# A change to a kernel

A Trainium2 kernel in raw Bass. Each change is traced through the code before it is run; then its result is given, and at the end why.

## The inputs

The reference program's inputs, by name, type and shape:

~~~text
x: float32 [1250, 512]
src: int32 [41250]
dst: int32 [41250]
L0_gnn_W: float32 [3, 512, 512]
L0_gnn_b: float32 [3, 512]
L0_ffn_Wa: float32 [3, 160, 160]
L0_ffn_ba: float32 [3, 160]
L0_ffn_Ws: float32 [3, 160, 160]
L0_ffn_bs: float32 [3, 160]
L1_gnn_W_l: float32 [512, 512]
L1_gnn_b_l: float32 [512]
L1_gnn_W_r: float32 [512, 512]
L1_gnn_gamma: float32 [512]
L1_gnn_beta: float32 [512]
L1_ffn_gate_w: float32 [512, 16]
L1_ffn_gate_b: float32 [16]
L1_ffn_shared_w1: float32 [512, 768]
L1_ffn_shared_b1: float32 [768]
L1_ffn_shared_w2: float32 [384, 512]
L1_ffn_shared_b2: float32 [512]
L1_ffn_shared_act: float32 [5]
L1_ffn_expert_w1: float32 [16, 512, 768]
L1_ffn_expert_b1: float32 [16, 768]
L1_ffn_expert_w2: float32 [16, 384, 512]
L1_ffn_expert_b2: float32 [16, 512]
L1_ffn_expert_act: float32 [16, 5]
~~~

## The kernel

This version passes the check below. Parts that the changes do not touch are left out, as marked.

~~~python
from contextlib import ExitStack
import concourse.bass as bass
from concourse import mybir
ALU = mybir.AluOpType
ACT = mybir.ActivationFunctionType
AX = mybir.AxisListType
F32 = mybir.dt.float32
F16 = mybir.dt.float16
F32R = mybir.dt.float32r
I32 = mybir.dt.int32
N = 1250
D = 512
E = 41250
NP = 125
NT = N // NP
FT = D // 128
# ... lines 17 to 46 left out
FFN_W = W1C + 3 * W2C + 3 * 4 + 4
IN1 = 108
OUT0, OUT1 = 128, 161
POS = 2
ROWS = POS * N
RC = 500
NRC = ROWS // RC
MAGIC = 12582912.0
NEXP = 16
TOPK = 2
INTER = 384
H2 = 2 * INTER
BS = 128
NB = 36
O_W2 = FT * H2
O_B1 = O_W2 + (INTER // 128) * D
WBUF = O_B1 + H2
EARLY = NT
NWB = 5
FREE = 3
PAIRS = ((0, 1), (2, 3), (5, 6))
NU = 9
KC = 81
# ... lines 70 to 76 stand in the diff
        def sb(name, shape, dt=F32):
            return ctx.enter_context(nc.sbuf_tensor(name, shape, dt))
        def sem(name):
            return ctx.enter_context(nc.semaphore(name))
        PS = ctx.enter_context(nc.psum_tensor("PS", [128, 8, 512], F32))
        ROWB = NT * D * 4
        WB_BYTES = FT * D * 4
        CTB = (NT * CW * 4 + 31) // 32 * 32
        BASE = (nc.sbuf_base + 31) // 32 * 32
        BIASB = LAYERS * D * 4
        nc.alloc_sbuf_tensor("arena", [128, (BASE - nc.sbuf_base + 6 * ROWB + CTB + 2 * WB_BYTES + BIASB) // 4], F32)
        def at(name, offset, shape, dt=F32):
            return nc.alloc_sbuf_tensor_at(name, shape, dt, offset=BASE + offset)
        R_X, R_XN, R_YH, R_YL, R_ZH, R_ZL, R_CT = [k * ROWB for k in range(7)]
        R_WH = R_CT + CTB
        R_WL = R_WH + WB_BYTES
        R_BIAS = R_WL + WB_BYTES
        X = at("X", R_X, [128, NT, D])
        XN = at("XN", R_XN, [128, NT, D])
        WNEXT = at("WNEXT", R_XN, [128, 2, FT, D])
        val = at("val", R_XN + 2 * WB_BYTES, [128, 2, D])
        CTR = at("CTR", R_CT, [128, NT, CW], F32R)
        CT = at("CT", R_CT, [128, NT, CW])
        XHAT = at("XHAT", R_ZL, [128, NT, D])
        YH = at("YH", R_YH, [128, NT, D], F32R)
        YL = at("YL", R_YL, [128, NT, D], F32R)
# ... lines 103 to 107 left out
        ht = at("HT", R_XN, [128, FT, N])
        h1h = at("H1H", R_ZH, [GU + 1, 2, 3, RC], F32R)
        h1l = [at("H1L0", R_ZL + 14400, [GU + 1, 3, RC], F32R), at("H1L1", R_BIAS, [GU + 1, 3, RC], F32R)]
        h2h = at("H2H", R_YL, [GU, 2, 3, RC], F32R)
        h2l = [at("H2L0", R_YL + 2 * 3 * RC * 4, [GU, 3, RC], F32R), at("H2L1", R_ZH + 2 * 3 * RC * 4, [GU, 3, RC], F32R)]
        ft = at("FTT", R_ZL, [FK3, ROWS], F32R)
        FS = at("FS", R_ZL + ROWB // 2, [128, 1040])
        FFNR = at("FFNR", R_YH, [128, FFN_W])
        ffn_at = [R_YH + (FFN_W * 4 + 31) // 32 * 32]
        def ffn_part(name, words, dt=F32R):
            t = at(name, ffn_at[0], [128, words], dt)
            ffn_at[0] += (words * 4 + 31) // 32 * 32
            assert ffn_at[0] <= R_YL
# ... lines 121 to 123 left out
        w2l = at("W2L", R_YL - 3 * W2C * 4, [128, 3 * W2C], F32R)[:, :].rearrange("p (k n) -> p k n", k=3)
        w3s = at("W3S", R_YL + 20480 - 96, [128, 3 * 8], F32R)[:, :].rearrange("p (k n) -> p k n", k=3)
        fmask = at("FMASK", R_YL + 20480 - 128, [128, 3])
        y3 = [at("Y30", R_YL + 18016, [8, RC]), at("Y31", ffn_at[0], [8, RC])]
        assert ROWS * 4 <= ROWB // 2 and FT * N * 4 <= ROWB
        f32 = lambda m: m.bitcast(F32)
        ET = at("ET", R_YH, [128, 2 * NT * D])
        XT = at("XTF", R_ZH, [128, NT * D])
        XTH = at("XTH", R_ZH, [128, FT, N], F32R)
        XTL = at("XTL", R_YH, [128, FT, N], F32R)
        YF = at("YF", R_YH, [128, NT * D])
        RT = at("RT", R_YL, [128, NT * D])
        QX = at("QX", R_XN, [128, NT * D])
        WB = at("WB", R_ZH, [128, NWB * WBUF])
        S_TEMP = R_ZH + WBUF * 4
        S_W1, S_W2 = R_CT, R_CT + 2 * FT * H2 * 4
        S_T = S_W2 + 2 * (INTER // 128) * D * 4
        SR1, SL1 = at("SR1", S_W1, [128, FT, H2]), at("SL1", S_W1, [128, FT, H2], F32R)
        SH1 = at("SH1", S_W1 + FT * H2 * 4, [128, FT, H2], F32R)
# ... lines 143 to 149 left out
        assert R_ZH + NWB * WBUF * 4 <= R_BIAS
# ... lines 151 to 194 left out
        CWT = at("CWT", R_XN, [128, N], F32R)
# ... lines 196 to 232 left out
        xtp_ready, xt_hi, xt_lo = sem("xtp_ready"), sem("xt_hi"), sem("xt_lo")
        b2_clear, b2_hi, b2_ready = sem("b2_clear"), sem("b2_hi"), sem("b2_ready")
        sw1_hi, sw2_hi, gw_hi = sem("sw1_hi"), sem("sw2_hi"), sem("gw_hi")
        sw1_ready, sw2_ready, gw_ready, sc_ready = sem("sw1_ready"), sem("sw2_ready"), sem("gw_ready"), sem("sc_ready")
        su_ready, sg_clip, su_clip = sem("su_ready"), sem("sg_clip"), sem("su_clip")
        s_sig, s_up, s_gs, s_t = sem("s_sig"), sem("s_up"), sem("s_gs"), sem("s_t")
        th_ready, tl_ready = sem("th_ready"), sem("tl_ready")
        cwt_hi, cwt_lo, cw_clear = sem("cwt_hi"), sem("cwt_lo"), sem("cw_clear")
        sxt_ps, sxt_hi, sxt_ready = sem("sxt_ps"), sem("sxt_hi"), sem("sxt_ready")
        minus_ready = sem("minus_ready")
        mean_ps, mean_f32 = sem("mean_ps"), sem("mean_f32")
        mean_hi, mean_ready = sem("mean_hi"), sem("mean_ready")
        hr_ps, hr_ready = sem("hr_ps"), sem("hr_ready")
        hp_ready, h_ready = sem("hp_ready"), sem("h_ready")
        hstat, hsd, hscale, hn_ready = sem("hstat"), sem("hsd"), sem("hscale"), sem("hn_ready")
        back_ready, back_read = sem("back_ready"), sem("back_read")
        xn_stored = sem("xn_stored")
        logit_ready, zmax_ready, exp_ready = sem("logit_ready"), sem("zmax_ready"), sem("exp_ready")
        sel_ready, rank_ready = sem("sel_ready"), sem("rank_ready")
        slots_ready, table_ps, tables_ready = sem("slots_ready"), sem("table_ps"), sem("tables_ready")
        sp_ready, sp_exp, sp_one, sp_ln = sem("sp_ready"), sem("sp_exp"), sem("sp_one"), sem("sp_ln")
        gathered = [sem("gathered0"), sem("gathered1")]
# ... lines 255 to 261 stand in the diff
        tt_ps, tt_ready, y_done, yo_ready = sem("tt_ps"), sem("tt_ready"), sem("y_done"), sem("yo_ready")
        dest_ready, scattered = sem("dest_ready"), sem("scattered")
        zeroed = sem("zeroed")
        z_added = sem("z_added")
        cw_ps = sem("cw_ps")
        out_stored = sem("out_stored")
        xn_dram = nc.dram_tensor("xn_dram", [N, D], F32, kind="Internal")
        w1f = FFNR[0:FK3, 0:W1C]
        w2f = FFNR[0:GU + 1, W1C:W1C + 3 * W2C].rearrange("p (k n) -> p k n", k=3)
        w3f = FFNR[0:GU, W1C + 3 * W2C:FFN_W - 4].rearrange("p (k n) -> p k n", k=3)
        b3f = FFNR[0:NP, FFN_W - 4:FFN_W].rearrange("p (n c) -> p n c", n=2)
        wj = sb("wj", [128, NEXP])
        cj = sb("cj", [128, NEXP])
        fk = FS[:, 0:NT * 64].rearrange("p (t g j) -> p t g j", t=NT, g=4)
        fm = FS[:, 960:1000].rearrange("p (t g) -> p t g", g=4)
        fg = FS[:, 1000:1040].rearrange("p (t g) -> p t g", g=4)
        feats = FS[:, 0:POS * NT * FK3].rearrange("p (s t k) -> p s t k", s=POS, t=NT)
        msk = sb("msk", [128, 8, NT])
        yv = FS[:, 640:640 + 80].rearrange("p (a t c) -> p a t c", a=2, c=2)
        res = FS[:, 720:720 + 40].rearrange("p (t c) -> p t c", c=2)
        oh2 = FS[:, 800:800 + 160].rearrange("p (t j) -> p t j", j=16)
        sage = sb("sage", [128, 3, FT])
        hst = sb("hst", [128, FT, 3, 6])
        hmv = sb("hmv", [128, FT, 2])
        hs = sb("hs", [128, 4, FT])
        gw = sb("gw", [128, FT, NEXP])
        gb = sb("gb", [NEXP, 1])
        acts = sb("acts", [128, NEXP + 1, 5])
        clampv = sb("clampv", [128, 5, NEXP + 1, 2])
        xg = YF[:, 0:2 * D].rearrange("p (b d) -> p b d", b=2)
        tt = YF[:, 2048:2048 + 2 * INTER].rearrange("p (b i n) -> p b i n", b=2, i=3)
        yo = YF[:, 2816:2816 + 2 * D].rearrange("p (b d) -> p b d", b=2)
        spare = bias[:, :, :].rearrange("p l n -> p (l n)")
        hb = [YF[:, 3840:3840 + H2], spare[:, 0:H2]]
        ss = [YF[:, 3840 + H2:3840 + H2 + INTER], spare[:, H2:H2 + INTER]]
        lgt = spare[0:NEXP, 0:N]
        tb = RT[:, 0:2 * INTER].rearrange("p (b i) -> p b i", b=2)
# ... lines 299 to 309 stand in the diff
            for d in dims:
                n *= d
            v = RT[:, rat[0]:rat[0] + n]
            rat[0] += n
            assert rat[0] <= NT * D, rat[0]
            names = "abcd"[:len(dims)]
            return v if len(dims) == 1 else v.rearrange(
                f"p ({' '.join(names)}) -> p {' '.join(names)}", **{c: d for c, d in zip(names, dims)})
        home = rcarve(NB).bitcast(I32)
        assert rat[0] <= 1024
        pr = rcarve(NT, NEXP)
        q = rcarve(NT, NEXP)
        oh = [rcarve(NT, NEXP), rcarve(NT, NEXP)]
        cum = rcarve(NT + 1, NEXP)
        posn = rcarve(NT, NEXP)
        rsmall = rcarve(10, NT)
        blkc = rcarve(6, NEXP)
        thr = rcarve(NT)
        le = rcarve(NEXP, NEXP)
        prod = rcarve(NEXP, NEXP)
        slotf = rcarve(TOPK, NT)
        slotp = rcarve(3, TOPK * NT)
        wsel = rcarve(TOPK, NT)
# ... lines 333 to 348 left out
        eb_i = sb("eb_i", [1, 4, NB], I32)
# ... lines 350 to 360 left out
        def ending(eng):
            return eng.value_load(eb_i[0:1, 3, 1:2], min_val=SURE - AHEAD, max_val=NB - AHEAD)
        def last_pair(eng):
            return eng.value_load(eb_i[0:1, 3, 0:1], min_val=(SURE + 1) // 2 - 1, max_val=NB // 2 - 1)
        CWT_PARTS = ((0, 4, 7, 0), (4, 6, 5, 0), (6, 10, 6, 0))
# ... lines 366 to 371 left out
        def _(sp):
            sp.dma_start(src_i[0:CHUNK, :], a["src"]).then_inc(load["edges"], 16)
            sp.dma_start(dst_i[0:CHUNK, :], a["dst"]).then_inc(load["edges"], 16)
            sp.dma_start(X[0:NP, :, :], a["x"].rearrange("(t p) d -> p t d", p=NP)).then_inc(load["x"], 16)
# ... lines 376 to 409 left out
            def load_weights(i, k, b):
                e = sp.value_load(eb_i[0:1, 0, bass.ds(b, 1)], min_val=0, max_val=NEXP - 1)
                off = sp.value_load(eb_i[0:1, 1, bass.ds(b, 1)], min_val=0, max_val=(NWB - 1) * WBUF)
                new = sp.value_load(eb_i[0:1, 2, bass.ds(b, 1)], min_val=0, max_val=1)
                if isinstance(b, int):
                    ahead, landed1, landed2 = b + EARLY - NWB + 1, 32 * i, 16 * i
                else:
                    ahead, landed1, landed2 = sp.to_reg(b + (EARLY - NWB + 1)), sp.to_reg(i * 32), sp.to_reg(i * 16)
                sp.wait_ge(tables_ready, 1)
                if not (isinstance(b, int) and b < 2):
                    sp.wait_ge(w1_in[k], landed1)
                    sp.wait_ge(w2_in[k], landed2)
                if isinstance(b, int):
                    if b == 0:
                        sp.wait_ge(su_ready, NU)
                    elif b < FREE:
                        sp.wait_ge(tl_ready, NU)
                    else:
                        sp.wait_ge(y_done, EARLY)
                else:
                    sp.wait_ge(y_done, ahead)
                w1v = a["w1"][bass.ds(e, 1), :, :].rearrange("o (f p) n -> p (o f) n", p=128)
                sp.dma_start(WB[:, bass.ds(off, FT * H2)].rearrange("p (f n) -> p f n", f=FT), w1v,
                             cond=new).then_inc(w1_in[k], 16)
                sp.dma_start(WB[:, bass.ds(off + O_B1, H2)], a["b1"][bass.ds(e, 1), :].to_broadcast([128, H2]),
                             cond=new).then_inc(w1_in[k], 16)
                w2v = a["w2"][bass.ds(e, 1), :, :].rearrange("o (f p) n -> p (o f) n", p=128)
                sp.dma_start(WB[:, bass.ds(off + O_W2, (INTER // 128) * D)].rearrange("p (f n) -> p f n", f=INTER // 128),
                             w2v, cond=new).then_inc(w2_in[k], 16)
# ... lines 439 to 447 stand in the diff
                with sp.If(i < last + 1):
# ... lines 449 to 456 stand in the diff
            pool.memset(ones[:, :], 1.0).then_inc(const_done, 1)
            pool.memset(below[:, :], 1.0).then_inc(const_done, 1)
            pool.iota(iota_lo[:, :, :], pattern=[[1, 128], [0, OWN]], base=0, channel_multiplier=0,
                      allow_small_or_imprecise_dtypes=True).then_inc(const_done, 1)
            pool.iota(iota_key[:, :, :], pattern=[[1, KEYS], [0, OWN]], base=0, channel_multiplier=0,
                      allow_small_or_imprecise_dtypes=True).then_inc(const_done, 1)
            pool.iota(iota_next[:, :, :], pattern=[[2, KEYS // 2], [1, 2]], base=1, channel_multiplier=0,
                      allow_small_or_imprecise_dtypes=True).then_inc(const_done, 1)
            pool.iota(s_iota[:, :], pattern=[[1, SKEYS]], base=0, channel_multiplier=0,
                      allow_small_or_imprecise_dtypes=True).then_inc(const_done, 1)
            pool.memset(XT[:, 0:D], 0.0).then_inc(const_done, 1)
            pool.iota(wj[:, :], pattern=[[-1, NEXP]], base=16, channel_multiplier=0,
                      allow_small_or_imprecise_dtypes=True).then_inc(const_done, 1)
            pool.iota(cj[:, :], pattern=[[1, NEXP]], base=0, channel_multiplier=0,
                      allow_small_or_imprecise_dtypes=True).then_inc(const_done, 1)
            pool.wait_ge(const_done, 10)
            pool.affine_select(out=ident[:, :], in_=ident[:, :], compare_op=ALU.not_equal, fill=1.0, base=0,
                               pattern=[[-1, 128]], channel_multiplier=1).then_inc(const_done, 1)
            pool.affine_select(out=below[:, :], in_=below[:, :], compare_op=ALU.is_gt, fill=0.0, base=0,
                               pattern=[[1, 128]], channel_multiplier=-1).then_inc(const_done, 1)
            pool.wait_ge(agg_ready, FT * len(SPLITS) * LAYERS)
            pool.memset(fmask[:, 0:1], 0.0).then_inc(ffn_consts, 1)
# ... lines 479 to 543 left out
                               pattern=[[1, NB], [-1, NB]], channel_multiplier=0).then_inc(const_done, 1)
            for n in range(NU):
                c0, w = SPLITS[n // 3]
                pool.wait_ge(th_ready, n + 1)
                pool.tensor_tensor(TL[:, n % 3, c0:c0 + w], st[:, n % 3, 0:w], f32(TH[:, n % 3, c0:c0 + w]), ALU.subtract
                                   ).then_inc(tl_ready, 1)
            pool.wait_ge(su_ready, NU)
            pool.wait_ge(tables_ready, 1)
            def gather(i, k, b):
                if not (isinstance(b, int) and b < 2):
                    pool.wait_ge(xt_ps, b - 1)
                turn = b + 1 if isinstance(b, int) else pool.to_reg(b + 1)
                pool.tensor_copy(idx[:, k:k + 1], tok[:, bass.ds(b, 1)]).then_inc(idx_ready, 1)
                pool.wait_ge(xn_stored, 16)
                pool.wait_ge(idx_ready, turn)
                pool.indirect_dma_start(xg[:, k, :], None, xn_dram[:, :],
                                        bass.IndirectOffsetOnAxis(idx[:, k:k + 1], 0)
                                        ).then_inc(gathered[k], 16)
            def scatter(k, b):
                if isinstance(b, int):
                    turn, seen = b + 1, 16 * b
                else:
                    turn, seen = pool.to_reg(b + 1), pool.to_reg(b * 16)
# ... lines 567 to 574 stand in the diff
                                        compute_op=ALU.add).then_inc(scattered, 16)
            for b in range(4):
                gather(0, b % 2, b)
            pool.wait_ge(zeroed, 16)
            last = last_pair(pool)
            def pair(i):
                gather(i, 0, i * 2)
                if not (isinstance(i, int) and i * 2 < AHEAD):
                    scatter(1, i * 2 - AHEAD)
                gather(i, 1, i * 2 + 1)
                scatter(0, i * 2 + 1 - AHEAD)
            pair(2)
            with pool.Fori(3, NB // 2) as i:
                with pool.If(i < last + 1):
                    pair(i)
            end = ending(pool)
            for j in range(AHEAD):
                scatter((j + 1) % 2, end + j)
            pool.wait_ge(scattered, pool.to_reg(last * 32 + 32))
        @block.scalar
        def _(act):
            def sqrt_of_var(k):
                act.wait_ge(var_ready, k + 1)
                nc.scalar.activation(sd[0:NP, :], mv[0:NP, :, 1], ACT.Sqrt).then_inc(sd_ready, 1)
            act.wait_ge(windows_ready, 1)
            def window_places(g):
                row = wbase_i[0:1, g:g + LOADS]
                return nc.values_load_multi_w_load_instructions(
                    row, engines=(mybir.EngineType.Activation,), min_val=0, max_val=N,
                    skip_runtime_bounds_check_because="DVE clamps the table to 0..N")[1]
            following = window_places(0)
            for g in range(NG):
# ... lines 607 to 613 left out
                nc.scalar.copy(CTR[0:NP, :, bass.ds(places[g % LOADS], WIN)],
# ... lines 615 to 620 left out
            def split_weight(k, raw, name, count):
                act.wait_ge(load[name], count)
                nc.scalar.copy(WH[:, :, :], raw).then_inc(wh_ready, 1)
# ... lines 624 to 637 left out
            for l in range(LAYERS):
                def relu_tiles(tiles):
                    for t in tiles:
# ... lines 641 to 648 left out
                        nc.scalar.copy(YH[0:NP, t, :], val[0:NP, t % 2, :]).then_inc(yh_ready, 1)
# ... lines 650 to 652 left out
                for s, (c0, w) in enumerate(SPLITS):
                    for f in range(FT):
# ... lines 655 to 657 left out
                        nc.scalar.copy(ZH[:, f, c0:c0 + w], PS[:, n % 6, 0:w]).then_inc(zh_ready, 1)
# ... lines 659 to 662 left out
            nc.scalar.copy(w1hi[0:FK3, :], w1f).then_inc(ffn_hi, 1)
            nc.scalar.copy(w3s[0:GU, :, 0:4], w3f).then_inc(ffn_hi, 1)
            nc.scalar.copy(w2h[0:GU + 1], w2f).then_inc(ffn_hi, 1)
# ... lines 666 to 680 left out
            def y3_copy(c):
# ... lines 682 to 684 left out
                nc.scalar.copy(y3[c % 2][:, :], PS[0:8, 7, 0:RC]).then_inc(y3_ready, 1)
            for c in range(NRC):
                act.wait_ge(feat_t, c + 1)
                nc.scalar.copy(ft[:, c * RC:(c + 1) * RC], PS[0:FK3, c, 0:RC]).then_inc(ft_hi, 1)
# ... lines 689 to 699 left out
            for n, (s, f) in enumerate(SF):
                c0, w = SPLITS[s]
                act.wait_ge(sxt_ps, n + 1)
                nc.scalar.copy(ZH[:, f, c0:c0 + w], PS[:, n % 4, 0:w]).then_inc(sxt_hi, 1)
            for t in range(NT):
                act.wait_ge(xn_ready, NT + t + 1)
                nc.scalar.copy(YH[0:NP, t, :], XN[0:NP, t, :]).then_inc(yh_ready, 1)
# ... lines 707 to 714 left out
            for n, (s, f) in enumerate(SF):
                c0, w = SPLITS[s]
                act.wait_ge(mean_f32, n + 1)
                nc.scalar.copy(ZH[:, f, c0:c0 + w], tmp[:, n % 2, 0:w]).then_inc(mean_hi, 1)
            act.wait_ge(load["gate"], 32)
            nc.scalar.copy(gwh[:, :, :], gw[:, :, :]).then_inc(gw_hi, 1)
            act.wait_ge(load["sw1"], 16)
            nc.scalar.copy(SH1[:, :, :], SR1[:, :, :]).then_inc(sw1_hi, 1)
            act.wait_ge(load["sw2"], 16)
            nc.scalar.copy(SH2[:, :, :], SR2[:, :, :]).then_inc(sw2_hi, 1)
# ... lines 725 to 731 left out
            for n, (s, f) in enumerate(SF):
                c0, w = SPLITS[s]
                act.wait_ge(xtp_ready, n + 1)
                nc.scalar.copy(XTH[:, f, c0:c0 + w], PS[:, n % 4, 0:w]).then_inc(xt_hi, 1)
# ... lines 736 to 742 left out
            nc.scalar.copy(b2s[0:KC, :], b2r[0:KC, :]).then_inc(b2_hi, 1)
# ... lines 744 to 755 left out
            def shared_hi(n):
                c0, w = SPLITS[n // 3]
                act.wait_ge(s_t, n + 1)
                nc.scalar.copy(TH[:, n % 3, c0:c0 + w], st[:, n % 3, 0:w]).then_inc(th_ready, 1)
            def combine_hi(part):
                t0, t1, bank, o = CWT_PARTS[part]
# ... lines 762 to 764 left out
                nc.scalar.copy(cwt[:, t0 * NP:t1 * NP], PS[0:KC, bank, o:o + (t1 - t0) * NP]).then_inc(cwt_hi, 1)
            shared_sigmoid(0)
            for n in range(NU):
                if n + 1 < NU:
                    shared_sigmoid(n + 1)
                shared_hi(n)
                if n == 2:
                    for part in range(3):
                        combine_hi(part)
            def turn_t(k, p):
                act.wait_ge(tt_ps, p + 1)
                nc.scalar.copy(tt[:, k, :, :], PS[:, 5, 0:INTER].rearrange("p (i n) -> p i n", i=3)).then_inc(tt_ready, 1)
            def sigmoid(k, b):
                e = act.value_load(eb_i[0:1, 0, bass.ds(b, 1)], min_val=0, max_val=NEXP - 1)
                act.wait_ge(clip_g, b + 1)
                if not (isinstance(b, int) and b < 2):
                    act.wait_ge(t_ready, b - 1)
                nc.scalar.activation(ss[k], hb[k][:, 0:H2:2], ACT.Sigmoid, scale=acts[:, bass.ds(e, 1), 0]
                                     ).then_inc(gate_sig, 1)
            def result(k, b):
                act.wait_ge(y_done, b + (EARLY + 1))
                if not isinstance(b, int):
                    act.wait_ge(scattered, act.to_reg(b * 16 - 16))
                elif b >= 2:
                    act.wait_ge(scattered, b * 16 - 16)
                nc.scalar.activation(yo[:, k, :], PS[:, 6 + k, :], ACT.Copy,
# ... lines 791 to 806 stand in the diff
                sigmoid(0, i * 2 - 2)
                split_hi(i, 0, i * 2, 0)
                if not (isinstance(i, int) and i < 2):
                    result(1, i * 2 - 3)
                split_hi(i, 0, i * 2, 1)
                turn_t(0, i * 2 - 2)
                rows_hi(1, i * 2 + 1)
                sigmoid(1, i * 2 - 1)
                split_hi(i, 1, i * 2 + 1, 0)
                result(0, i * 2 - 2)
                split_hi(i, 1, i * 2 + 1, 1)
# ... lines 818 to 828 stand in the diff
                with act.If(i < last + 1):
                    pair(i)
            end = ending(act)
            sigmoid(0, end + 3)
            result(1, end + 2)
            turn_t(0, end + 3)
            sigmoid(1, end + 4)
            result(0, end + 3)
            turn_t(1, end + 4)
            result(1, end + 4)
        @block.tensor
        def _(pe):
            pe.wait_ge(const_done, 2)
            pe.wait_ge(base_ready, 1)
            nc.tensor.matmul(PS[:, 7, 0:NCH], ones[0:1, :], dstf[0:1, 0:NCH], start=True, stop=True).then_inc(base_read, 1)
            def chunk_counts(g, x, start, stop):
                b, c = g // BATCH, g * OWN + x
                lb = c // (OWN * BATCH)
                return nc.tensor.matmul(PS[0:128, g % 6, 0:KEYS], oh_lo[lb % RING][0:CHUNK, c // OWN % BATCH, :, c % OWN],
                                        oh_key[b % RING][0:CHUNK, g % BATCH, :, x] if x < OWN
                                        else oh_next[b % RING][0:CHUNK, g % BATCH, :], start=start, stop=stop)
            for g in range(NG):
                if g % BATCH == 0:
# ... lines 852 to 870 left out
            slow = pe.value_load(flag_i[0:1, 0:1], min_val=0, max_val=1)
# ... lines 872 to 1061 left out
            def shared_up(n):
# ... lines 1063 to 1065 left out
                    pe.wait_ge(sw1_ready, 1)
                if n == 2:
                    pe.wait_ge(lgt_ready, len(SPLITS))
                if n >= 3:
                    pe.wait_ge(sg_clip, n - 2)
                    pe.wait_ge(su_clip, n - 2)
                if n == 5:
                    pe.wait_ge(cwt_lo, 3)
                for h in range(2):
                    cols = slice(h * INTER + c * 128, h * INTER + (c + 1) * 128)
                    for f in range(FT):
                        for j, (wt, x) in enumerate(((SH1, XTH), (SL1, XTH), (SH1, XTL))):
                            mm = nc.tensor.matmul(PS[:, PAIRS[n % 3][h], 0:w], wt[:, f, cols], x[:, f, c0:c0 + w],
                                                  start=(f == 0 and j == 0), stop=(f == FT - 1 and j == 2))
                mm.then_inc(su_ready, 1)
            shared_up(0)
            for t in range(NT):
                if t % 4 == 0:
                    pe.wait_ge(lgt_ready, t // 4 + 1)
                mm = nc.tensor.transpose(PS[0:NP, 4, t * NEXP:(t + 1) * NEXP], lgt[:, t * NP:(t + 1) * NP],
                                         ident[0:NEXP, 0:NEXP])
            mm.then_inc(logit_ready, 1)
            def turn_rows(i, k, b):
# ... lines 1089 to 1094 stand in the diff
            def up_bank_free(p):
# ... lines 1096 to 1112 stand in the diff
                if not (isinstance(p, int) and p < 1):
                    pe.wait_ge(tt_ready, p)
                for j in range(3):
                    mm = nc.tensor.transpose(PS[:, 5, j * 128:(j + 1) * 128], tb[:, k, j * 128:(j + 1) * 128], ident[:, :])
                mm.then_inc(tt_ps, 1)
            def turn_combine(part):
                t0, t1, bank, o = CWT_PARTS[part]
                for t in range(t0, t1):
                    mm = nc.tensor.transpose(PS[0:KC, bank, o + (t - t0) * NP:o + (t - t0 + 1) * NP], cw[0:NP, t, :],
                                             ident[0:NP, 0:NP])
                mm.then_inc(cw_ps, 1)
            def shared_down(t):
                s = min(t // 4, 2)
                pe.wait_ge(tl_ready, 3 * (s + 1))
                if t == 0:
                    pe.wait_ge(sw2_ready, 1)
                    pe.wait_ge(b2_ready, 1)
                if t == 1:
                    pe.wait_ge(su_clip, NU - 1)
                if t >= 2:
                    pe.wait_ge(z_added, t - 1)
                nodes, bank = slice(t * NP, (t + 1) * NP), DOWN[t % 2]
                for c in range(3):
# ... lines 1136 to 1140 left out
            def down(i, k, b):
                off = pe.value_load(eb_i[0:1, 1, bass.ds(b, 1)], min_val=0, max_val=(NWB - 1) * WBUF)
                pe.wait_ge(w2_in[k], i * 16 + 16)
                pe.wait_ge(tt_ready, b + 1)
                if isinstance(b, int) and b < 2:
                    pe.wait_ge(z_added, EARLY)
                else:
                    pe.wait_ge(yo_ready, b - 1)
                for j in range(3):
                    mm = nc.tensor.matmul(PS[:, 6 + k, :], tt[:, k, j, :], WB[:, bass.ds(off + (O_W2 + j * D), D)],
# ... lines 1151 to 1181 left out
            pe.wait_ge(z_added, EARLY)
# ... lines 1183 to 1202 left out
        def _(dve):
# ... lines 1204 to 1209 left out
            def normalise(t, c0=0, c1=D):
                return v.tensor_scalar(XN[0:NP, t, c0:c1], X[0:NP, t, c0:c1], mv[0:NP, t, 0:1], rstd[0:NP, t:t + 1],
# ... lines 1212 to 1264 left out
            for b in range(NBAT):
# ... lines 1266 to 1271 left out
                if 0 <= t < NT:
                    ins = v.bn_stats(stats[0:NP, t, 0, :], X[0:NP, t, :])
# ... lines 1274 to 1284 left out
                if 0 <= t < NT:
                    v.tensor_scalar(XHAT[0:NP, t, :], X[0:NP, t, :], mv[0:NP, t, 0:1], rstd[0:NP, t:t + 1],
# ... lines 1287 to 1290 left out
            link(v.tensor_reduce(bad[0:CHUNK, 1:2], where[0:CHUNK, :], AX.X, ALU.min))
# ... lines 1292 to 1296 left out
            link(v.tensor_reduce(bad[0:1, 3:4], later[0:1, :, :].rearrange("p a g -> p (a g)"), AX.X, ALU.min))
# ... lines 1298 to 1305 left out
            slow = dve.value_load(flag_i[0:1, 0:1], min_val=0, max_val=1)
            with dve.If(slow > 0):
# ... lines 1308 to 1313 left out
                with dve.Fori(0, PASSES) as w:
# ... lines 1315 to 1331 left out
                    with dve.Fori(0, NSG) as g:
                        for j in range(CPG):
                            v.tensor_scalar(s_lo[0:CHUNK, j, 0:NP], s_iota[0:CHUNK, 0:NP],
                                            lo[0:CHUNK, bass.ds(g * CPG + j, 1)], None, ALU.is_equal)
                            ins = v.tensor_scalar(s_ohk[0:CHUNK, j, :], s_iota[0:CHUNK, :],
                                                  s_key[0:CHUNK, bass.ds(g * CPG + j, 1)], None, ALU.is_equal)
                        ins.then_inc(slow_onehot, 1)
                        dve.wait_ge(slow_group, w * NSG + g + 1)
                        dest = CT[0:NP, :, bass.ds(w * SWIN, SWIN)]
# ... lines 1341 to 1363 left out
            def split_weight(k, raw):
                dve.wait_ge(wh_ready, k + 1)
                v.tensor_tensor(WL[:, :, :], raw, f32(WH[:, :, :]), ALU.subtract).then_inc(w_ready, 1)
# ... lines 1367 to 1386 left out
            for l in range(LAYERS):
# ... lines 1388 to 1396 left out
                for t in range(NT + 1):
# ... lines 1398 to 1410 left out
                    if l == LAYERS - 1 and t < NT:
                        dve.wait_ge(lin_read, t + 1)
                        link(v.scalar_tensor_tensor(out=X[0:NP, t, :], in0=tmp[0:NP, t % 2, :], scalar=0.0,
                                                    in1=X[0:NP, t, :], op0=ALU.max, op1=ALU.add))
                        link(v.bn_stats(stats[0:NP, t, 0, :], X[0:NP, t, :]))
# ... lines 1416 to 1427 left out
            link(v.tensor_reduce(fm[0:NP, :, :], fk[0:NP, :, :, :], AX.X, ALU.max))
# ... lines 1429 to 1471 left out
            for c in range(NRC):
# ... lines 1473 to 1475 left out
                for t in (2 * c, 2 * c + 1):
                    ins = v.tensor_tensor(X[0:NP, t, :], X[0:NP, t, :], XN[0:NP, t, :], ALU.add)
                link(ins)
                for t in (2 * c, 2 * c + 1):
                    v.bn_stats(stats[0:NP, t, 0, :], X[0:NP, t, 0:OUT0])
                    v.bn_stats(stats[0:NP, t, 1, :], X[0:NP, t, OUT1:D])
# ... lines 1482 to 1506 left out
            for pos in range(POS):
# ... lines 1508 to 1510 left out
                view = X[0:NP, :, 128 + 16 * pos:144 + 16 * pos]
                link(v.tensor_tensor(view, view, oh2[0:NP, :, :], ALU.add))
            link(v.tensor_tensor(X[0:NP, :, 160], X[0:NP, :, 160], msk[0:NP, 7, :], ALU.add))
            for t in range(NT):
                ins = v.bn_stats(stats[0:NP, t, 2, :], X[0:NP, t, OUT0:OUT1])
# ... lines 1516 to 1527 left out
            for t in range(NT):
                v.tensor_tensor(X[0:NP, t, :], X[0:NP, t, :], XN[0:NP, t, :], ALU.add).then_inc(xn_added, 1)
# ... lines 1530 to 1569 left out
            for t in range(NT):
                dve.wait_ge(back_ready, t + 1)
                v.tensor_tensor(X[0:NP, t, :], PS[0:NP, 2 + t % 2, :], X[0:NP, t, :], ALU.add).then_inc(back_read, 1)
                dve.wait_ge(back_read, t + 1)
                link(v.bn_stats(stats[0:NP, t, 0, :], X[0:NP, t, :]))
# ... lines 1575 to 1604 left out
            def combine_lo(part):
                t0, t1, bank, o = CWT_PARTS[part]
                lo_rows = cwt[32:32 + NEXP + 1, t0 * NP:t1 * NP]
                dve.wait_ge(cwt_hi, part + 1)
                v.tensor_tensor(lo_rows, PS[32:32 + NEXP + 1, bank, o:o + (t1 - t0) * NP], f32(lo_rows), ALU.subtract
# ... lines 1610 to 1618 left out
            link(v.tensor_reduce(col(0), logits, AX.X, ALU.max))
            v.tensor_tensor(R(q), logits, over(col(0)), ALU.subtract).then_inc(zmax_ready, 1)
            dve.wait_ge(exp_ready, 1)
            link(v.tensor_reduce(col(1), R(pr), AX.X, ALU.add))
            link(v.reciprocal(col(1), col(1)))
            link(v.tensor_tensor(R(pr), R(pr), over(col(1)), ALU.mult))
            for k in range(TOPK):
                link(v.tensor_reduce(col(2 + k), R(pr), AX.X, ALU.max))
                link(v.tensor_tensor(R(q), R(pr), over(col(2 + k)), ALU.is_equal))
                link(v.tensor_tensor(R(q), R(q), wjt, ALU.mult))
                link(v.tensor_reduce(col(4), R(q), AX.X, ALU.max))
                link(v.tensor_tensor(R(oh[k]), wjt, over(col(4)), ALU.is_equal))
                if k == 0:
                    link(v.scalar_tensor_tensor(out=R(pr), in0=R(oh[0]), scalar=-4.0, in1=R(pr),
                                                op0=ALU.mult, op1=ALU.add))
            link(v.tensor_tensor(col(5), col(2), col(3), ALU.add))
            link(v.reciprocal(col(5), col(5)))
            v.tensor_tensor(wsel[0:NP, 0, :], col(2), col(5), ALU.mult)
            link(v.tensor_tensor(wsel[0:NP, 1, :], col(3), col(5), ALU.mult))
            dve.wait_ge(cw_clear, 4)
            for k in range(TOPK):
                link(v.tensor_tensor(R(pr) if k else R(posn), R(oh[k]), over(wsel[0:NP, k, :]), ALU.mult))
            for col in range(0, KC, 32):
                link(v.tensor_tensor(cw[0:NP, :, col:col + NEXP], R(posn), R(pr), ALU.add))
            link(v.tensor_tensor(R(q), R(oh[0]), R(oh[1]), ALU.add))
            for t in range(NT):
                ins = v.tensor_tensor(cum[0:NP, t + 1, :], cum[0:NP, t, :], q[0:NP, t, :], ALU.add)
                if t < NT - 1:
                    link(ins)
# ... lines 1648 to 1660 stand in the diff
                e = dve.value_load(eb_i[0:1, 0, bass.ds(b, 1)], min_val=0, max_val=NEXP - 1)
                off = dve.value_load(eb_i[0:1, 1, bass.ds(b, 1)], min_val=0, max_val=(NWB - 1) * WBUF)
                rows, one_e, b1, p = 128, bass.ds(e, 1), WB[:, bass.ds(off + O_B1, H2)], b
                hi_g, lo_g = clampv[0:rows, 0, one_e, 0], clampv[0:rows, 1, one_e, 0]
                hi_u, lo_u = clampv[0:rows, 0, one_e, 1], clampv[0:rows, 1, one_e, 1]
                gate, upv = hb[k][0:rows, 0:H2:2], hb[k][0:rows, 1:H2:2]
                dve.wait_ge(hb_ready, p + 1)
                if not (isinstance(p, int) and p < 2):
                    dve.wait_ge(t_ready, p - 1)
                v.tensor_tensor(hb[k][0:rows].rearrange("p (h c) -> p h c", h=2), PS[0:rows, 2 * k:2 * k + 2, 0:INTER],
                                b1.rearrange("p (h c) -> p h c", h=2), ALU.add).then_inc(clip_done, 1)
                dve.wait_ge(clip_done, p + 1)
                v.tensor_scalar(gate, gate, lo_g, hi_g, ALU.max, ALU.min).then_inc(clip_g, 1)
                v.tensor_scalar(upv, upv, lo_u, hi_u, ALU.max, ALU.min).then_inc(clip_u, 1)
                then()
                dve.wait_ge(gate_sig, p + 1)
                v.scalar_tensor_tensor(out=ss[k][0:rows], in0=gate, scalar=acts[0:rows, one_e, 1], in1=ss[k][0:rows],
                                       op0=ALU.mult, op1=ALU.mult).then_inc(t_gs, 1)
                dve.wait_ge(t_gs, p + 1)
                dve.wait_ge(clip_u, p + 1)
                if not (isinstance(p, int) and p < 2):
                    dve.wait_ge(tt_ps, p - 1)
                v.scalar_tensor_tensor(out=tb[0:rows, k, :], in0=upv, scalar=acts[0:rows, one_e, 2], in1=ss[k][0:rows],
                                       op0=ALU.add, op1=ALU.mult).then_inc(t_ready, 1)
            def z_add(t, p):
                dve.wait_ge(y_done, p + 1)
                v.tensor_tensor(X[0:NP, t, :], PS[0:NP, DOWN[t % 2], :], X[0:NP, t, :], ALU.add).then_inc(z_added, 1)
# ... lines 1688 to 1701 left out
            link(v.tensor_reduce(BC(1), prod[:, :, 0:NT], AX.X, ALU.add))
            link(v.tensor_tensor(prod[:, :, :], BC(1).rearrange("p (o e) -> p o e", o=1).to_broadcast([128, NEXP, NEXP]),
                                 le[:, :, :], ALU.mult))
            link(v.tensor_reduce(BC(2), prod[:, :, :], AX.X, ALU.add))
# ... lines 1706 to 1709 left out
            for k in range(TOPK):
                link(v.tensor_tensor(R(pr), R(oh[k]), R(posn), ALU.mult))
                link(v.tensor_reduce(slotf[0:NP, k, :], R(pr), AX.X, ALU.add))
# ... lines 1713 to 1738 left out
            link(v.tensor_reduce(ebf[0:1, 0, 0:NB], cnt_e[0:1, :, :], AX.X, ALU.add))
# ... lines 1740 to 1744 left out
            link(v.tensor_reduce(one(2), prodb[0:1, :, :], AX.X, ALU.add))
            link(v.tensor_scalar(one(3), one(2), -(NWB + 1) / 2, 1.0 / NWB, ALU.add, ALU.mult))
            link(v.tensor_scalar(one(3), one(3), MAGIC, None, ALU.add))
            link(v.tensor_scalar(one(3), one(3), -MAGIC, None, ALU.add))
            link(v.scalar_tensor_tensor(out=one(4), in0=one(3), scalar=-float(NWB), in1=one(2), op0=ALU.mult, op1=ALU.add))
            link(v.tensor_scalar(one(4), one(4), -1.0, float(WBUF), ALU.add, ALU.mult))
            v.tensor_copy(eb_i[0:1, 0, :], one(0))
            v.tensor_copy(eb_i[0:1, 1, :], one(4))
            v.tensor_copy(eb_i[0:1, 2, :], one(1))
# ... lines 1754 to 1756 left out
            v.tensor_copy(eb_i[0:1, 3, 0:1], ebf[0:1, 3, 0:1])
            link(v.tensor_scalar(eb_i[0:1, 3, 1:2], ebf[0:1, 3, 0:1], 2.0, float(2 - AHEAD), ALU.mult, ALU.add))
# ... lines 1759 to 1761 left out
            link(v.tensor_scalar(padrow, nodef[:, 0:1], float(N), None, ALU.add))
            link(v.tensor_scalar(filled, wslot[:, :], 0.0, None, ALU.not_equal))
            link(v.scalar_tensor_tensor(out=filled, in0=PS[:, 4, 0:NB], scalar=padrow, in1=filled,
                                        op0=ALU.subtract, op1=ALU.mult))
            v.tensor_scalar(home, filled, padrow, None, ALU.add).then_inc(tables_ready, 1)
            dve.wait_ge(tables_ready, 1)
            last = last_pair(dve)
            shared_clip(7)
            shared_act(6)
            shared_clip(8)
            shared_act(7)
            z_add(0, 0)
            shared_act(8)
            for t in range(1, 4):
                z_add(t, t)
            split_lo(0, 0, 0)
            z_add(4, 4)
            split_lo(0, 0, 1)
            z_add(5, 5)
            rows_lo(0, 0)
            z_add(6, 6)
            z_add(7, 7)
# ... lines 1784 to 1790 stand in the diff
                units(0, i * 2 - 2, lambda: rows_lo(0, i * 2))
                split_lo(0, i * 2, 0)
                split_lo(0, i * 2, 1)
                units(1, i * 2 - 1, lambda: rows_lo(1, i * 2 + 1))
                split_lo(1, i * 2 + 1, 0)
                split_lo(1, i * 2 + 1, 1)
            pair(1)
            pair(2)
            with dve.Fori(3, NB // 2) as i:
                with dve.If(i < last + 1):
                    pair(i)
            end = ending(dve)
            units(0, end + 3, lambda: None)
            units(1, end + 4, lambda: None)
def kernel(**inputs):
    import numpy as np
    import concourse.bacc as bacc
    from concourse.bass_utils import run_bass_kernel_spmd
    g = {k: np.asarray(v) for k, v in inputs.items()}
    edges = lambda e: e.reshape(NCH, CHUNK).T
    ffn = np.zeros((NP, FFN_W), np.float32)
    w1 = ffn[0:FK3, 0:W1C].reshape(3, FK, W1C)
# ... lines 1813 to 1850 left out
~~~

## The check

Each version is built for the chip and then run in the instruction-level simulator with its race detector on. The run must end, and the outputs must be finite and agree with the reference within bounds. A version can fail by a data race, a semaphore race, a deadlock, NaN or inf, wrong values, a read of memory that it has not written, or a refusal by the build. The simulator fills memory that was never written with NaN and refuses most reads of bytes that still belong to an earlier tile. The race detector takes semaphore waits and drains, with what follows from them, as order. Queue order serves between TensorE's matmuls and transposes, except in the row-tile case below; on another engine it does not order a compute instruction's write after an earlier compute instruction's read, whatever the distance. It also counts as data races, when nothing orders them, two engines on one PSUM bank and 32-partition quadrant, reads included; two matmuls from different row tiles of one tiling mode into one bank and quadrant; and two Pool instructions in which different Q7 cores both read or both write the same 16 partitions, the cores being counted from each operand's start partition. A wait on an engine's compute instruction covers its earlier compute instructions. Most reads of SBUF or PSUM bytes last written under another tensor's name are refused, padding included.

## Change 1, to the kernel above

~~~diff
--- before.py
+++ after.py
@@ -70,7 +70,8 @@
 DOWN = (7, 3)
 ASSIGN = TOPK * NT
 AHEAD = 5
-HEAD = 6
+HEAD = 5
+FR = 3
 def build(nc, a, out):
     ctx = ExitStack()
     with ctx:
@@ -255,7 +256,7 @@
         w1_in = [sem("w1_in0"), sem("w1_in1")]
         w2_in = [sem("w2_in0"), sem("w2_in1")]
         xt_ps, xgt_ready = sem("xt_ps"), sem("xgt_ready")
-        xgt_hi, w1_hi, w1_lo, out_head = sem("xgt_hi"), sem("w1_hi"), sem("w1_lo"), sem("out_head")
+        xgt_hi, xgt_f, w1_hi, w1_lo, out_head = sem("xgt_hi"), sem("xgt_f"), sem("w1_hi"), sem("w1_lo"), sem("out_head")
         hb_ready, clip_done, clip_g, gate_sig, t_gs, t_ready = (
             sem("hb_ready"), sem("clip_done"), sem("clip_g"), sem("gate_sig"), sem("t_gs"), sem("t_ready"))
         clip_u = sem("clip_u")
@@ -299,11 +300,12 @@
         cw = invc[:, 0:NT * KC].rearrange("p (t e) -> p t e", t=NT)
         b2r = tmp[:, 0, :]
         SB1, SGL, SGH, SUL, SUH, SAB, SUB = 0, 2, 3, 4, 5, 6, 7
-        W1B = FT * H2 * 4
-        W1H = [at("W1H0", R_XN + ROWB - W1B, [128, FT, H2], F32R), at("W1H1", R_X, [128, FT, H2], F32R)]
-        W1L = [at("W1L0", R_YL + ROWB - W1B, [128, FT, H2], F32R), at("W1L1", R_X + W1B, [128, FT, H2], F32R)]
-        XGH = at("XGH", R_YH + 4096, [128, 2, FT, 128], F32R)
-        XGL = at("XGL", R_YL + 4096, [128, 2, FT, 128], F32R)
+        W1B = FR * H2 * 4
+        W1H = [at("W1H0", R_XN + 8192, [128, FR, H2], F32R), at("W1H1", R_X, [128, FR, H2], F32R)]
+        W1L = [at("W1L0", R_YL + ROWB - W1B, [128, FR, H2], F32R), at("W1L1", R_X + W1B, [128, FR, H2], F32R)]
+        XGH = at("XGH", R_YH + 4096, [128, 2, FR, 128], F32R)
+        XGL = at("XGL", R_YL + 4096, [128, 2, FR, 128], F32R)
+        xgf = YF[:, 1792:2048].rearrange("p (b n) -> p b n", b=2)
         rat = [2 * INTER]
         def rcarve(*dims):
             n = 1
@@ -439,9 +441,6 @@
             last = last_pair(sp)
             for b in range(FREE):
                 load_weights(b // 2, b % 2, b)
-            for t in range(NT):
-                sp.wait_ge(z_added, t + 1)
-                sp.dma_start(out[t * NP:(t + 1) * NP, :], X[0:NP, t, :]).then_inc(out_head if t < HEAD else out_stored, 16)
             for b in range(FREE, 4):
                 load_weights(b // 2, b % 2, b)
             with sp.Fori(2, NB // 2) as i:
@@ -449,8 +448,8 @@
                     for k in range(2):
                         load_weights(i, k, i * 2 + k)
             sp.wait_ge(zeroed, 16)
-            sp.wait_ge(out_head, 16 * HEAD)
-            sp.wait_ge(out_stored, 16 * (NT - HEAD))
+            sp.wait_ge(out_head, 16)
+            sp.wait_ge(out_stored, 16)
         @block.gpsimd
         def _(pool):
             pool.memset(ident[:, :], 0.0).then_inc(const_done, 1)
@@ -567,8 +566,8 @@
                 if not (isinstance(b, int) and b < 1):
                     pool.wait_ge(scattered, seen)
                 pool.tensor_copy(dest_i[:, k:k + 1], home[:, bass.ds(b, 1)]).then_inc(dest_ready, 1)
-                pool.wait_ge(out_head, 16 * HEAD)
-                pool.wait_ge(out_stored, 16 * (NT - HEAD))
+                pool.wait_ge(out_head, 16)
+                pool.wait_ge(out_stored, 16)
                 pool.wait_ge(yo_ready, turn)
                 pool.wait_ge(dest_ready, turn)
                 pool.indirect_dma_start(out[:, :], bass.IndirectOffsetOnAxis(dest_i[:, k:k + 1], 0), yo[:, k, :], None,
@@ -791,16 +790,22 @@
                                      scale=wslot[:, bass.ds(b, 1)]).then_inc(yo_ready, 1)
             act.wait_ge(tables_ready, 1)
             last = last_pair(act)
+            def store(t0, t1, stored):
+                act.wait_ge(z_added, t1)
+                nc.scalar.dma_start(out[t0 * NP:t1 * NP, :].rearrange("(t p) d -> p t d", p=NP), X[0:NP, t0:t1, :]
+                                    ).then_inc(stored, 16)
             def rows_hi(k, b):
                 act.wait_ge(xt_ps, b + 1)
-                nc.scalar.copy(XGH[:, k, :, :], PS[:, 4, :].rearrange("p (f n) -> p f n", f=FT)).then_inc(xgt_hi, 1)
+                nc.scalar.copy(XGH[:, k, :, :], PS[:, 4, 0:FR * 128].rearrange("p (f n) -> p f n", f=FR)
+                               ).then_inc(xgt_hi, 1)
+                nc.scalar.copy(xgf[:, k, :], PS[:, 4, FR * 128:D]).then_inc(xgt_f, 1)
             def split_hi(i, k, b, h):
                 off = act.value_load(eb_i[0:1, 1, bass.ds(b, 1)], min_val=0, max_val=(NWB - 1) * WBUF)
                 cols = slice(h * INTER, (h + 1) * INTER)
                 act.wait_ge(w1_in[k], i * 32 + 32)
                 if not (isinstance(b, int) and b < 2):
                     act.wait_ge(hb_ready, b - 1)
-                raw = WB[:, bass.ds(off, FT * H2)].rearrange("p (f n) -> p f n", f=FT)
+                raw = WB[:, bass.ds(off, FR * H2)].rearrange("p (f n) -> p f n", f=FR)
                 nc.scalar.copy(W1H[k][:, :, cols], raw[:, :, cols]).then_inc(w1_hi, 1)
             def pair(i):
                 rows_hi(0, i * 2)
@@ -818,11 +823,13 @@
                 turn_t(1, i * 2 - 1)
             split_hi(0, 0, 0, 0)
             split_hi(0, 0, 0, 1)
+            store(0, HEAD, out_head)
             rows_hi(0, 0)
             rows_hi(1, 1)
-            act.wait_ge(out_head, 16 * HEAD)
+            act.wait_ge(out_head, 16)
             split_hi(0, 1, 1, 0)
             split_hi(0, 1, 1, 1)
+            store(HEAD, NT, out_stored)
             pair(1)
             pair(2)
             with act.Fori(3, NB // 2) as i:
@@ -1089,6 +1096,7 @@
                 pe.wait_ge(gathered[k], i * 16 + 16)
                 if not (isinstance(b, int) and b < 1):
                     pe.wait_ge(xgt_ready, b)
+                    pe.wait_ge(xgt_f, b)
                 for f in range(FT):
                     mm = nc.tensor.transpose(PS[:, 4, f * 128:(f + 1) * 128], xg[:, k, f * 128:(f + 1) * 128], ident[:, :])
                 mm.then_inc(xt_ps, 1)
@@ -1096,17 +1104,22 @@
                 if not (isinstance(p, int) and p < 2):
                     pe.wait_ge(clip_done, p - 1)
             def up(k, b, between):
-                pe.wait_ge(xgt_ready, b + 1)
+                off = pe.value_load(eb_i[0:1, 1, bass.ds(b, 1)], min_val=0, max_val=(NWB - 1) * WBUF)
+                pe.wait_ge(xgt_f, b + 1)
                 up_bank_free(b)
                 for h in range(2):
                     if h and between:
                         between()
                     cols = slice(h * INTER, (h + 1) * INTER)
                     pe.wait_ge(w1_lo, b * 2 + (h + 1))
-                    for f in range(FT):
+                    nc.tensor.matmul(PS[:, 2 * k + h, 0:INTER], xgf[:, k, :],
+                                     WB[:, bass.ds(off + (FR * H2 + h * INTER), INTER)], start=True, stop=False)
+                    if h == 0:
+                        pe.wait_ge(xgt_ready, b + 1)
+                    for f in range(FR):
                         for j, (x, wt) in enumerate(((XGH, W1H), (XGL, W1H), (XGH, W1L))):
                             mm = nc.tensor.matmul(PS[:, 2 * k + h, 0:INTER], x[:, k, f, :], wt[k][:, f, cols],
-                                                  start=(f == 0 and j == 0), stop=(f == FT - 1 and j == 2))
+                                                  start=False, stop=(f == FR - 1 and j == 2))
                 mm.then_inc(hb_ready, 1)
             def turn_act(k, p):
                 pe.wait_ge(t_ready, p + 1)
@@ -1648,13 +1661,13 @@
             ins.then_inc(sel_ready, 1)
             def rows_lo(k, b):
                 dve.wait_ge(xgt_hi, b + 1)
-                v.tensor_tensor(XGL[:, k, :, :], PS[:, 4, :].rearrange("p (f n) -> p f n", f=FT), f32(XGH[:, k, :, :]),
+                v.tensor_tensor(XGL[:, k, :, :], PS[:, 4, 0:FR * 128].rearrange("p (f n) -> p f n", f=FR), f32(XGH[:, k, :, :]),
                                 ALU.subtract).then_inc(xgt_ready, 1)
             def split_lo(k, b, h):
                 off = dve.value_load(eb_i[0:1, 1, bass.ds(b, 1)], min_val=0, max_val=(NWB - 1) * WBUF)
                 cols = slice(h * INTER, (h + 1) * INTER)
                 dve.wait_ge(w1_hi, b * 2 + (h + 1))
-                raw = WB[:, bass.ds(off, FT * H2)].rearrange("p (f n) -> p f n", f=FT)
+                raw = WB[:, bass.ds(off, FR * H2)].rearrange("p (f n) -> p f n", f=FR)
                 v.tensor_tensor(W1L[k][:, :, cols], raw[:, :, cols], f32(W1H[k][:, :, cols]), ALU.subtract
                                 ).then_inc(w1_lo, 1)
             def units(k, b, then):
@@ -1784,7 +1797,7 @@
             rows_lo(1, 1)
             for t in range(8, NT):
                 z_add(t, t)
-            dve.wait_ge(out_stored, 16 * (NT - HEAD))
+            dve.wait_ge(out_stored, 16)
             split_lo(1, 1, 0)
             split_lo(1, 1, 1)
             def pair(i):
~~~

### Trace

1. Hunks in order.
- Constants: HEAD goes from 6 to 5, and FR = 3 is new.
- New semaphore `xgt_f`.
- W1H, W1L, XGH and XGL shrink to FR chunks. New `xgf` is YF words 1792 to 2048.
- SP loses ten stores of X. Its closing waits become `out_head` 16 and `out_stored` 16.
- `scatter` on Pool gets the same two counts.
- ACT gains `store`. `rows_hi` becomes two copies out of bank 4, and `split_hi` takes FR chunks.
- The ACT preamble gains two `store` calls.
- PE `turn_rows` gains a wait on `xgt_f`.
- PE `up` gains an fp32 matmul from `xgf` and WB, and the rest of the group gets start=False.
- DVE `rows_lo` and `split_lo` take FR chunks. Its wait before `split_lo(1, 1, 0)` becomes 16.

2. Layout. ROWB is 10*512*4 = 20480 and W1B is 3*768*4 = 9216.
- W1H0 is XN+8192 to 17408, inside its old 8192 to 20480.
- W1L0 is YL+11264 to 20480, inside its old range.
- XGH is YH+4096 to 7168. `xgf` is words 1792 to 2048, bytes 7168 to 8192, which is the tail of the old XGH. `tt` starts at word 2048, so nothing new is overlaid.
- XGL is YL+4096 to 7168, past `home`, which ends by word 1024.
- W1H1 is X+0 to 9216 and W1L1 is X+9216 to 18432.

3. Is X stored before it is overwritten? A tile takes 2048 bytes. W1H1 reaches into tile 4 (8192 to 10240), so tiles 0 to 4 must be out first. `store(0, HEAD, out_head)` covers exactly those five, and ACT does `act.wait_ge(out_head, 16)` before `split_hi(0, 1, 1, 0)`. W1L1 covers parts of tiles 4 to 8. DVE waits `out_stored` 16 for 5 to 9, and `w1_hi` 3 follows ACT's wait for tile 4. Each semaphore gets one DMA of 16, so 16 is the full count, as the Trainium skill's DMA page requires. Closed.

4. Do the stores deadlock?
- ACT issues both `split_hi(0,0,0,·)`, then waits `z_added` 5. DVE reaches `z_add(4, 4)` after `split_lo(0, 0, 0)`, which needs only `w1_hi` 1, already issued.
- `rows_hi(0, 0)` now follows `z_added` 5. Its consumer `rows_lo(0, 0)` already sat after `z_add(5, 5)`, so PE gets `xgt_ready` 1 no later in program order than before.
- `store(HEAD, NT, ...)` waits `z_added` 10. DVE's `rows_lo(1, 1)` needs `xgt_hi` 2 from the earlier `rows_hi(1, 1)`, then it runs `z_add(8)` and `z_add(9)`.
- DVE then waits for `out_stored`, which ACT issues after both `split_hi(0,1,1,·)`. Those need block 1's weights, which wait for `tl_ready` and not for any store.

No cycle appears in the printed lines. The PE order is left out.

5. SP without its stores: the removed `z_added` waits also held back block 3. `load_weights` for b = 3 keeps `sp.wait_ge(y_done, EARLY)`, meaning ten `shared_down` groups have finished reading S_W1 and S_W2. The z_adds that may still run touch only X and PSUM. Closed on the printed lines.

6. The fp32 matmul. `WB[:, bass.ds(off + (FR * H2 + h * INTER), INTER)]` starts at 2304 + 384h, which is row block f = 3 with the same `cols` half. `xgf` holds transposed columns 384 to 512, the same f = 3, so the product is right.
- Both operands are F32 in SBUF, as in `down` (tt and WB). The output is 384 columns, within one bank.
- start=True stands on the first matmul of bank 2k+h; the nine that follow accumulate.
- Has WB landed? `w1_lo` follows `w1_hi`, which follows ACT's wait on `w1_in`. Is its slot reloaded early? The loader waits for `y_done`, incremented by `down`, which on PE follows `up` of that block. Closed.

7. Reuse of `xgf`: ACT rewrites slot k in `rows_hi(k, b)` after `xt_ps` b+1. XGH is rewritten on the same wait and read by the same `up(b-2)`. Because the new read comes before the XGH reads inside `up`, any order that protects XGH protects `xgf`. The calls lie in left-out lines.

8. Bank 4 against PE: `turn_rows` for b waits `xgt_ready` b and `xgt_f` b. These cover DVE's read and ACT's second copy of the previous rows, so the transposes do not collide with either reader.

9. Bank 4 between the two readers. ACT runs
`nc.scalar.copy(XGH[:, k, :, :], PS[:, 4, 0:FR * 128]...).then_inc(xgt_hi, 1)`
and next
`nc.scalar.copy(xgf[:, k, :], PS[:, 4, FR * 128:D]).then_inc(xgt_f, 1)`.
DVE's `rows_lo` does `dve.wait_ge(xgt_hi, b + 1)` and reads `PS[:, 4, 0:FR * 128]`. Does anything order that DVE read with ACT's second copy?
- For b = 0: the first copy raises `xgt_hi` to 1. DVE is released and reads columns 0 to 384 of bank 4, 128 partitions. ACT meanwhile reads columns 384 to 512 of bank 4, 128 partitions.
- `xgt_f` is waited on only by PE, in `turn_rows` and `up`. DVE has no wait on it.
- ACT has no wait on `xgt_ready` between its copies. A wait on `xgt_hi` covers the first copy and earlier ACT compute instructions, not the later copy.

The columns are disjoint, yet the bank and all four quadrants are the same. The Trainium skill's PSUM page states that ScalarE-read with VectorE-read on one bank and quadrant collides even at disjoint columns, and the check counts reads. The old code had one ACT copy, finished before DVE's read, so the pair is new.

10. Could some other wait hide it at b = 0? Between `rows_hi(0, 0)` and `rows_lo(0, 0)`, DVE passes `z_add(5, 5)`, gated by `y_done` 6 from PE. PE reaches `xgt_f` only in `up(0)` and `turn_rows(0,1,1)`. The latter waits `xgt_ready` 1, which comes from this same `rows_lo`, so it cannot precede it. `up(0)` raises `hb_ready`, on which the next DVE wait is in `units`, later still. At b = 2 and in the steady loop, `rows_lo(0, i * 2)` runs inside `units` for block i*2-2, after waits on `hb_ready`, `clip_done` and perhaps `t_ready` for older blocks. None of these follows `xgt_f` of block b. The pair is unordered on every block.

11. Weighing: storage, stores, indices and matmul values close on the printed lines. The fault is the pair in step 9, present from the first block, independent of timing for a detector that goes by waits. No build refusal and no earlier hang was found. The forecast is a PSUM bank conflict on bank 4 between ACT's `xgf` copy and DVE's `rows_lo`, reported as a data race.

Verdict before the run: it fails with a data race (chance of passing: 4 in 100).

### Result

The version failed with a data race.

~~~text
PsumBankConflict: PSUM bank conflict (core 0): DVE READ(PS) and the earlier Activation READ(PS) both use PSUM bank 4, partitions 0-31, and nothing orders them: the earlier instruction is Activation instruction #415 and engine DVE is only synchronized with Activation instructions through #414.
Prior Instruction I-3219 : ACT TensorCopy out=[dt.float32@YF_86_set+1792:[[5120, 128], [1, 128]]] in=[dt.float32@PS_set+2432:[[4096, 128], [1, 128]]]  update:S[xgt_f]++1
Current Instruction I-11216 : DVE TensorTensor wait:S[xgt_hi]>=1 out=[dt.float32r@XGL_112_set:[[768, 128], [1, 384]]] in=[dt.float32@PS_set+2048:[[4096, 128], [1, 384]], dt.float32@XGH_111_set:[[768, 128], [1, 384]]] op=AluOpType.subtract  update:S[xgt_ready]++1
~~~

## Trying a fix

Step 9 found it. Activation instruction #415 is `rows_hi`'s second copy, `YF+1792` from `PS+2432`, signalling `xgt_f`. DVE's `rows_lo(0, 0)` waits `xgt_hi` 1, which covers only #414. `rows_lo` needs `xgt_f` b + 1 before its bank 4 read; both `rows_lo` parities share this line.

~~~diff
--- before.py
+++ after.py
@@ -1662,4 +1662,5 @@
             def rows_lo(k, b):
                 dve.wait_ge(xgt_hi, b + 1)
+                dve.wait_ge(xgt_f, b + 1)
                 v.tensor_tensor(XGL[:, k, :, :], PS[:, 4, 0:FR * 128].rearrange("p (f n) -> p f n", f=FR), f32(XGH[:, k, :, :]),
                                 ALU.subtract).then_inc(xgt_ready, 1)
~~~

`xgt_f` b + 1 is raised by the second copy of the same block, so both ACT reads precede DVE's. That copy needs only `xt_ps`, so no cycle arises. The next `xgt_f` increment follows `turn_rows`, which waits for `xgt_ready` and hence for DVE's new wait, so the count is safe. The left-out PE order and a later fault in the fp32 matmul or the stores remain the risks, but the printed lines close on them. Chance of passing: 86 in 100.

The patched version passed the check.

The run confirms that waiting for `xgt_f` cures the race; the patched version was not run on a chip. DVE gives up only the overlap with the second copy that the fault consisted of. The wait on `xgt_hi` is now redundant but harmless. The forecast's "needs only `xt_ps`" leaves out that `rows_hi(0, 0)` sits behind `store(0, HEAD, out_head)`, which waits for `z_added` 5. DVE reaches `z_add(4, 4)` before `rows_lo(0, 0)`, so no cycle follows.

## Why change 1 failed

The deciding rule, two engines on one bank and quadrant with reads included, is in the check and on the Trainium skill's PSUM page. Before the change, ACT's only read of the bank in `rows_hi` raised `xgt_hi` itself, so DVE's wait covered it.

A chip would be harmed if the reads overlap: the page reports ScalarE-read with VectorE-read at disjoint columns raising `PSUM_COLLISION` and returning wrong data. This kernel on a chip: not run.

The trace in hindsight. The forecast before the first run was right, for the right cause. Steps 9 and 10 decided it.

Loose in step 5: it has `shared_down` reading S_W1, but the printed reader of S_W1 (`SH1`, `SL1`) is `shared_up`; the matmuls of `shared_down` are left out. The finding is unaffected.

The patched version's pass settles, for the checker, the doubts of steps 3 to 8 on stores, deadlock, weight slots and `xgf` reuse. Steps 4, 6 and 7 leaned on left-out PE lines.

To carry over. When one engine's read of a PSUM bank is split into two instructions, check that each of them is ordered before or after another engine's access to that bank and quadrant, even if the columns are disjoint.
